# A change to a kernel

A Trainium2 kernel in raw Bass. Each change is traced through the code before it is run; then its result is given, and at the end why.

## The inputs

From the reference program:

~~~python
kernel_name = 'mk_adaln_ffn_d1_seqx_r2_35e75b'
~~~

The reference program's inputs, by name, type and shape:

~~~text
x: float32 [2, 2048, 512]
cond_1024: float32 [2, 512]
L0_cond_Wq: float32 [512, 512]
L0_cond_bq: float32 [512]
L0_cond_Wk: float32 [512, 512]
L0_cond_bk: float32 [512]
L0_cond_Wv: float32 [512, 512]
L0_cond_bv: float32 [512]
L0_cond_Wo: float32 [512, 512]
L0_cond_bo: float32 [512]
L0_ffn_wqkv: float32 [2, 512, 1536]
L0_ffn_q_scale: float32 [2, 64]
L0_ffn_k_scale: float32 [2, 64]
L0_ffn_wo: float32 [2, 512, 512]
L0_ffn_ln_g: float32 [2, 512]
L0_ffn_ln_b: float32 [2, 512]
L0_ffn_w1: float32 [2, 512, 2730]
L0_ffn_b1: float32 [2, 2730]
L0_ffn_w2: float32 [2, 1365, 512]
L0_ffn_b2: float32 [2, 512]
~~~

## The kernel

This version passes the check below. Parts that the changes do not touch are left out, as marked.

~~~python
from collections import namedtuple
from contextlib import ExitStack
import numpy as np
import concourse.bass as bass
from concourse import mybir
F32 = mybir.dt.float32
F32R = mybir.dt.float32r
I32 = mybir.dt.int32
ALU = mybir.AluOpType
ACT = mybir.ActivationFunctionType
AX_X = mybir.AxisListType.X
P = 128
QUAD = 4
RSQRT_SEED = float(0x5F3759DF)
RSQRT_SEED_OF_NEGATIVE_HALF = RSQRT_SEED - float(1 << 30) - float(1 << 22)
MASKED = -1.0e37
START = 1
Heads = namedtuple("Heads", "h k q body")
Loads = namedtuple("Loads", "h stage rope scales masks body")
def rope_tables(n, dim, window):
    half = np.arange(0, dim, 2, dtype=np.float32)
    inv_freq = (np.float32(1.0) / np.power(np.float32(10000.0), half / np.float32(dim))).astype(np.float32)
# ... lines 23 to 32 left out
def band_masks():
    i = np.arange(P)[:, None]
    j = np.arange(3 * P)[None, :] - 2 * P
    seen = (j <= i) & (j >= i - 2 * P)
    rows = [np.where(seen & (j >= lowest), 0.0, MASKED) for lowest in (0, -P, -2 * P)]
    return np.stack(rows, axis=1).astype(np.float32)
def adaln_ffn_program(nc, x, cond, wqT, bq, wk, bk, wvT, bv, woT, bo,
                      wqkv, q_scale, k_scale, wo, ln_g, ln_b, w1, b1, w2, b2, out):
    B, N, D = x.shape
    L, _, QKV = wqkv.shape
    HD = q_scale.shape[1]
    INNER = QKV // 3
    H = INNER // HD
    HID = w2.shape[1]
    CH = 16
    CHD = D // CH
    KT_ = D // P
    PAIRS = INNER // P
    TB = N // P
    TILES = B * TB
    BLOCKS = TILES // QUAD
    BPB = TB // QUAD
    HM = -(-HID // P)
    ROWS = [min(P, HID - m * P) for m in range(HM)]
    WIN = 3
    SLOTS = QUAD + WIN - 1
    HALF = D // 2
    BROWS = N + 1
    SROWS = B * BROWS
    CA = CH // 2
    CW = CA + HALF + CA
# ... lines 64 to 71 left out
    x_in = nc.dram_tensor("x_layer_in", (SROWS, D), F32).ap()
    x_mid = nc.dram_tensor("x_after_attention", (SROWS, D), F32).ap()
# ... lines 74 to 77 left out
    def sem(name):
        sems.append(ctx.enter_context(nc.semaphore(name)))
        return sems[-1]
    def sb_in(stack):
        return lambda name, shape, dt=F32: stack.enter_context(nc.sbuf_tensor(name, shape, dt))
    def pair(sb, name, shape):
        return sb(name + "_hi", shape, F32R), sb(name + "_lo", shape, F32R)
    with ctx:
# ... lines 86 to 89 left out
        bank = [ctx.enter_context(nc.psum_tensor(f"bank{i}", [P, 512], F32)) for i in range(5)]
        pt_banks = ctx.enter_context(nc.psum_tensor("bank56", [P, 2, 512], F32))
        bank += [pt_banks[:, 0, :], pt_banks[:, 1, :]]
        bank += [ctx.enter_context(nc.psum_tensor("bank7", [P, 512], F32))]
# ... lines 94 to 190 left out
        started = ctx.enter_context(nc.semaphore("started"))
# ... lines 192 to 199 left out
        c_ctx_set = sem("c_ctx_set"); c_ctxT_mm = sem("c_ctxT_mm"); c_ctxT_hi = sem("c_ctxT_hi")
        c_ctxT_lo = sem("c_ctxT_lo"); c_o_mm = sem("c_o_mm"); c_o_set = sem("c_o_set")
        c_stored = [sem(f"c_stored{i}") for i in range(2)]
        a_const_in = sem("a_const_in"); a_scale_in = sem("a_scale_in"); a_rope_in = sem("a_rope_in")
# ... lines 204 to 229 left out
        f_u_hi = sem("f_u_hi"); f_u_lo = sem("f_u_lo"); f_w2_mm = sem("f_w2_mm"); f_res_step = sem("f_res_step")
        f_out_set = sem("f_out_set"); f_stored = [sem(f"f_stored{i}") for i in range(QUAD)]
        a_over = sem("a_over")
        STEPS = range(-1, TILES + 1)
        W_ORDER = (1, 0, 2, 3)
        GROUPS = PAIRS // 2
        NORM_STEPS = 14
# ... lines 237 to 242 left out
        SPLIT_BY_ACT = 3
        FHTS = BLOCKS * KT_
        LAST = BLOCKS - 1
        def row_of(block, tile):
            return (block * QUAD + tile) * P + block // BPB
        def res_steps(n, j):
            done = n * QUAD + j + 1
            return done + max(0, done - (L - 1) * BLOCKS * QUAD)
        def row_of_tile(x):
            return x * P + x // TB
        def here(x):
            return 0 <= x < TILES
        def load_shifted(sp, src, dst, row, done):
            sp.dma_start(dst[:, 0:HALF], src[bass.ds(row + 1, P), 0:HALF]).then_inc(done, 16)
            sp.dma_start(dst[:, HALF:D], src[bass.ds(row, P), HALF:D]).then_inc(done, 16)
        def load_shifted_block(eng, src, dst, row, done):
            for half, first in ((slice(0, HALF), row + 1), (slice(HALF, D), row)):
                eng.dma_start(dst[:, :, half], src[bass.ds(first, QUAD * P), half].rearrange("(j p) d -> p j d", p=P))\
                   .then_inc(done, 16)
        def stage_up(eng, l, m):
            for side in range(2):
                c0 = side * HID + m * P
                eng.dma_start(f_stage1[:, m % 2, side, :, 0:ROWS[m]],
                              w1[bass.ds(l, 1), :, c0:c0 + ROWS[m]].rearrange("a (k p) n -> p (a k) n", p=P))\
                   .then_inc(f_stage1_in[m % 2], 16)
        def stage_down(eng, l, m):
            eng.dma_start(f_stage2[0:ROWS[m], m % 2, :],
                          w2[bass.ds(l, 1), m * P:m * P + ROWS[m], :].rearrange("a p n -> (a p) n"))\
               .then_inc(f_stage2_in[m % 2], 16)
        T01, T23 = -1, -2
        SLOT = {0: 0, 1: 1, 2: 2, 3: 3, 4: 4, 5: 5, T01: 6, 6: 7, T23: 8, 7: 9, 8: 10, 9: 11, 10: 12}
        assert HM == 11 and BLOCKS % 2 == 0
        def pair_of(u, what, end):
            return 4 + 2 * (((what if end else SLOT[what]) + u * len(SLOT)) % 2)
        def waits_end(eng):
            eng.sem_inc(waits_over[eng.engine], 1)
        def three_passes(pe, dst, w, m, start, stop):
            pe.matmul(dst, w[0], m[0], start=start, stop=False)
            pe.matmul(dst, w[0], m[1], start=False, stop=False)
            return pe.matmul(dst, w[1], m[0], start=False, stop=stop)
# ... lines 283 to 285 left out
        def _(sp):
            def condition(loads):
                def store(t):
                    sp.wait_ge(c_o_set, START + t + 1)
                    sp.dma_start(x_in[row_of_tile(t) + 1:row_of_tile(t) + 1 + P, :], out_tiles[:, t % 2, :])\
                      .then_inc(c_stored[t % 2], 16)
# ... lines 292 to 340 left out
                def load_h(x):
                    if x >= QUAD:
                        sp.wait_ge(a_hT_mm, START + l * TILES + x - QUAD + 1)
                    load_shifted(sp, x_in, a_h[:, x % QUAD, :], row_of_tile(x), a_h_in[x % QUAD])
                def load_res(x):
                    if x >= 2:
                        sp.wait_ge(a_out_set, START + l * TILES + x - 1)
                    sp.dma_start(a_res[:, x % 2, :], x_in[row_of_tile(x) + 1:row_of_tile(x) + 1 + P, :])\
                      .then_inc(a_res_in[x % 2], 16)
                def store(x):
                    sp.wait_ge(a_out_set, START + l * TILES + x + 1)
                    sp.dma_start(x_mid[row_of_tile(x) + 1:row_of_tile(x) + 1 + P, :], out_tiles[:, x % 2, :])\
                      .then_inc(a_stored[x % 2], 16)
                def carry(blk):
                    g = l * TILES + (blk + 1) * QUAD
                    for done in (a_KT_hi, a_KT_lo, a_V_hi, a_V_lo):
                        sp.wait_ge(done, START + g)
                    waits_end(sp)
                    sp.wait_ge(a_PV_mm[1], START + (g - 2) * GROUPS)
                    for part in range(2):
                        keys, values = a_KT[part][:].bitcast(F32), a_V[:].bitcast(F32)
                        sp.dma_start(keys[:, :, 0:2 * P], keys[:, :, QUAD * P:SLOTS * P]).then_inc(a_carried, 16)
                        sp.dma_start(values[:, part, :, :, :], values[:, QUAD + part, :, :, :]).then_inc(a_carried, 16)
                def load_stage(n):
                    c = W_ORDER[n]
                    src = wqkv[bass.ds(l, 1), :, c * INNER:(c + 1) * INNER] if c < 3 else wo[bass.ds(l, 1), :, :]
                    if n >= 2:
                        sp.wait_ge(a_w_lo, START + 4 * l + n - 1)
                    sp.dma_start(a_stage[n % 2][:], src.rearrange("a (k p) n -> p (a k) n", p=P))\
                      .then_inc(a_stage_in[n % 2], 16)
                def load_rope():
                    sp.dma_start(a_rope[:], rope_dram.rearrange("p (t c d) -> p t c d", t=TB, c=4)).then_inc(a_rope_in, 16)
                def load_scales():
                    for w, v in ((0, q_scale), (2, k_scale)):
                        row = v[bass.ds(l, 1), :]
                        sp.dma_start(a_qk_scale[:, w, :], row.to_broadcast([P, HD])).then_inc(a_scale_in, 16)
                        sp.dma_start(a_qk_scale[:, w + 1, 0:HD // 2],
                                     row[:, HD // 2:HD].to_broadcast([P, HD // 2])).then_inc(a_scale_in, 16)
                        sp.dma_start(a_qk_scale[:, w + 1, HD // 2:HD],
                                     row[:, 0:HD // 2].to_broadcast([P, HD // 2])).then_inc(a_scale_in, 16)
                def load_masks():
                    sp.dma_start(a_masks[:], mask_dram.rearrange("p (v n) -> p v n", v=3)).then_inc(a_const_in, 16)
# ... lines 383 to 411 left out
            def feed(l, loads):
# ... lines 413 to 422 left out
                sp.sem_inc(a_over, 1)
                for w, v in ((0, ln_g), (1, ln_b)):
                    sp.dma_start(f_ln[:, w, :], v[bass.ds(l, 1), :].rearrange("a (k p) -> p (a k)", p=P)).then_inc(f_small_in, 16)
                for m in range(HM):
                    if m >= 2:
                        sp.wait_ge(f_w1_hi, START + HM * l + m - 1)
                        sp.wait_ge(f_w1_lo, START + HM * l + m - 1)
                        sp.wait_ge(f_w2_hi, START + HM * l + m - 1)
                        sp.wait_ge(f_w2_lo, START + HM * l + m - 1)
                    if m >= 2:
                        stage_up(sp, l, m)
                        stage_down(sp, l, m)
                    if m == 0:
                        for side in range(2):
                            c0 = side * HID
                            sp.dma_start(f_b1[:, side, 0:HM - 1],
                                         b1[bass.ds(l, 1), c0:c0 + (HM - 1) * P].rearrange("a (m p) -> p (a m)", p=P))\
                              .then_inc(f_small_in, 16)
                            sp.dma_start(f_b1[0:ROWS[-1], side, HM - 1:HM],
                                         b1[bass.ds(l, 1), c0 + (HM - 1) * P:c0 + HID].rearrange("a p -> p a"))\
                              .then_inc(f_small_in, 16)
                        sp.dma_start(f_b2[:], b2[bass.ds(l, 1), :].to_broadcast([P, D])).then_inc(f_small_in, 16)
                for blk in range(0, BLOCKS):
                    n = l * BLOCKS + blk
                    for j in range(QUAD):
                        sp.wait_ge(f_stored[j], START + n * 16)
                        sp.dma_start(f_res[:, j, :], x_mid[bass.ds(row_of(blk, j) + 1, P), :])\
                          .then_inc(f_res_in[j], 16)
                    for j in range(QUAD if l == L - 1 else 0):
                        sp.wait_ge(f_res_step, START + res_steps(n, j - 2) if j >= 2 else START + res_steps(n - 1, QUAD - 1))
                        sp.dma_start(f_x[:, j % 2, :], x_rows[bass.ds((blk * QUAD + j) * P, P), :])\
                          .then_inc(f_x_in[j % 2], 16)
                    if blk == LAST and loads:
                        for done in (f_hT_mm, f_hT_hi, f_hT_lo):
                            sp.wait_ge(done, START + (l + 1) * FHTS)
                        sp.wait_ge(f_w1_lo, START + (l + 1) * HM)
                        sp.wait_ge(f_w2_lo, START + (l + 1) * HM)
                        waits_end(sp)
                        loads.stage(0)
                        loads.stage(1)
                        loads.scales()
                        for x in range(QUAD):
                            loads.h(x)
                        sp.wait_ge(f_g_mm, START + n * HM + 2)
                        loads.rope()
                        loads.stage(2)
                        loads.stage(3)
                        sp.wait_ge(f_w2_mm, START + n * HM + 8)
                        loads.masks()
                    for j in range(QUAD):
                        sp.wait_ge(f_out_set, START + n * QUAD + j + 1)
                        if l < L - 1:
                            sp.dma_start(x_in[bass.ds(row_of(blk, j) + 1, P), :], f_res[:, j, :])\
                              .then_inc(f_stored[j], 16)
                        else:
                            sp.dma_start(out_rows[bass.ds((blk * QUAD + j) * P, P), :], f_res[:, j, :])\
                              .then_inc(f_stored[j], 16)
            now = attention(0)
            condition(now)
            for l in range(0, L):
                now.body()
                now = attention(l + 1) if l + 1 < L else None
                feed(l, now)
            for i in range(QUAD):
                sp.wait_ge(f_stored[i], START + L * (BLOCKS * 16))
        @block.tensor
        def _(pe):
            def transpose_tile(dst, src):
                for k in range(KT_):
                    mm = pe.transpose(dst[:, k * P:(k + 1) * P], src[:, k * P:(k + 1) * P], ident[:])
                return mm
            def condition(heads):
                pe.wait_ge(zero_set, START + 1)
                def warm_up(count):
                    for _ in range(count):
                        pe.matmul(bank[0][:], zero[:, 0:P], zero[:], start=True, stop=True)
                warm_up(7)
                pe.wait_ge(c_cond_in, START + 16)
                pe.wait_ge(c_wq_in, START + KT_ * 16)
                for m in range(KT_):
                    for k in range(KT_):
                        mm = pe.matmul(bank[6][:, m * B:(m + 1) * B], c_wq[:, k, m * P:(m + 1) * P], c_cond[:, k, :],
                                       start=(k == 0), stop=(k == KT_ - 1))
                mm.then_inc(c_q_mm, 1)
                pe.wait_ge(ident_in, START + 16)
                pe.wait_ge(c_x_in[0], START + 16)
                transpose_tile(bank[7], c_x[:, 0, :]).then_inc(c_xT_mm, 1)
                pe.wait_ge(c_q_set, START + 2)
                pe.wait_ge(c_wk_in, START + 16)
                for k in range(KT_):
                    for m in range(KT_):
                        mm = pe.matmul(bank[1][:, k * B * CH:(k + 1) * B * CH], c_wk[:, m, k * P:(k + 1) * P],
                                       c_qblk[:, m, :, :].rearrange("p b h -> p (b h)"),
                                       start=(m == 0), stop=(m == KT_ - 1))
                pe.wait_ge(c_bk_set, START + 1)
                for m in range(KT_):
                    mm = pe.matmul(bank[2][:, 0:B * CH], c_bk_wide[:, m, :],
                                   c_qblk[:, m, :, :].rearrange("p b h -> p (b h)"),
                                   start=(m == 0), stop=(m == KT_ - 1))
                mm.then_inc(c_A_mm, 1)
                pe.wait_ge(started, 1)
                def x_T(t):
                    pe.wait_ge(c_x_in[t % QUAD], START + (t // QUAD + 1) * 16)
                    pe.wait_ge(c_xT_lo, START + t)
                    transpose_tile(bank[6], c_x[:, t % QUAD, :]).then_inc(c_xT_mm, 1)
                def v(t):
                    b = t // TB
                    pe.wait_ge(c_xT_hi, START + t + 1)
                    pe.wait_ge(c_xT_lo, START + t + 1)
                    if t >= 2:
                        pe.wait_ge(c_ctx_set, START + t - 1)
                    if t == 0:
                        pe.wait_ge(c_Ab_hi, START + 1)
                        pe.wait_ge(c_Ab_lo, START + 1)
                        pe.wait_ge(c_wvo_hi, START + 1)
                        pe.wait_ge(c_wvo_lo, START + 1)
                    for half in range(2):
                        for k in range(KT_):
                            mm = three_passes(pe, bank[2 + 2 * (t % 2) + half][:, 0:CA + HALF],
                                              [c_xT[i][:, t % 2, k, :] for i in range(2)],
                                              [c_wv[i][:, k, half, b * CA:b * CA + CA + HALF] for i in range(2)],
                                              k == 0, k == KT_ - 1)
                        mm.then_inc(c_v_mm, 1)
                def ctx_T(t):
                    pe.wait_ge(c_ctx_set, START + t + 1)
                    pe.wait_ge(c_ctxT_lo, START + t)
                    transpose_tile(bank[7], c_ctx[:, t % 2, :]).then_inc(c_ctxT_mm, 1)
                def o(t):
                    pe.wait_ge(c_ctxT_hi, START + t + 1)
                    pe.wait_ge(c_ctxT_lo, START + t + 1)
                    if t == 0:
                        pe.wait_ge(c_wvo_hi, START + 2)
                        pe.wait_ge(c_wvo_lo, START + 2)
                    if t >= 2:
                        pe.wait_ge(c_o_set, START + t - 1)
                    for k in range(KT_):
                        mm = three_passes(pe, bank[t % 2][:], [c_ctxT[i][:, t % 2, k, :] for i in range(2)],
                                          [c_wo[i][:, k, :] for i in range(2)], k == 0, k == KT_ - 1)
                    mm.then_inc(c_o_mm, 1)
                for t in range(TILES):
                    if t + 1 < TILES:
                        x_T(t + 1)
                    v(t)
                    if t >= 1:
                        ctx_T(t - 1)
                    if t >= 2:
                        o(t - 2)
                pe.wait_ge(c_xT_lo, START + TILES)
                heads.h()
                o(TILES - 2)
                ctx_T(TILES - 1)
                pe.wait_ge(c_ctxT_lo, START + TILES)
                heads.k()
                o(TILES - 1)
                heads.q()
            def attention(l):
                G = l * TILES
                def h_T(x):
                    pe.wait_ge(a_h_in[x % QUAD], START + (l * BLOCKS + x // QUAD + 1) * 32)
                    if x == 1:
                        pe.wait_ge(a_hT_lo, START + G + 1)
                    if x == 2:
                        pe.wait_ge(a_hT_lo, START + G + 2)
                    if x >= 3:
                        pe.wait_ge(a_PT_lo, START + (G + x - 3) * PAIRS + 2)
                    transpose_tile(h_turn, a_h[:, x % QUAD, :]).then_inc(a_hT_mm, 1)
                def q_T(x):
                    pe.wait_ge(a_q_rotated, START + G + x + 1)
                    if x == 0:
                        pe.wait_ge(a_hT_lo, START + G + 2)
                    else:
                        pe.wait_ge(a_PT_lo, START + (G + x - 1) * PAIRS + 2)
                    transpose_tile(q_turn, a_qrot[:]).then_inc(a_QT_mm, 1)
                def k_T(x):
                    pe.wait_ge(a_k_normed, START + G + x + 1)
                    if x >= 2:
                        pe.wait_ge(a_O_sum[1], START + GROUPS * (G + x - 1))
                    transpose_tile(k_turn, a_krot[:]).then_inc(a_KT_mm, 1)
                def project(which, x, dst, done):
                    if x == 0:
                        pe.wait_ge(a_w_lo, START + 4 * l + W_ORDER.index(which) + 1)
                    for k in range(KT_):
                        mm = three_passes(pe, dst[:], [a_hT[i][:, x % 2, k, :] for i in range(2)],
                                          [a_w[which][i][:, k, :] for i in range(2)], k == 0, k == KT_ - 1)
                    mm.then_inc(done, 1)
                def k_project(x):
                    pe.wait_ge(a_hT_hi, START + G + x + 1)
                    pe.wait_ge(a_hT_lo, START + G + x + 1)
                    if x == 1:
                        pe.wait_ge(a_V_lo, START + G + 1)
                    if x >= 2:
                        pe.wait_ge(a_O_sum[0], START + GROUPS * (G + x - 2) + 1)
                    project(1, x, work, a_k_mm)
                def q_project(x):
                    if x == 0:
                        pe.wait_ge(a_k_copied, START + G + 1)
                        pe.wait_ge(a_k_squared, START + G + 1)
                    else:
                        pe.wait_ge(a_hT_hi, START + G + x + 1)
                        pe.wait_ge(a_hT_lo, START + G + x + 1)
                    if x >= 2:
                        pe.wait_ge(a_S_masked, START + (G + x - 2) * H + H // 2 + 1)
                    project(0, x, q_work(x), a_q_mm)
                def v_project(x):
                    if x == 0:
                        pe.wait_ge(a_q_copied, START + G + 1)
                        pe.wait_ge(a_q_squared, START + G + 1)
                        pe.wait_ge(f_u_raw, START + l * BLOCKS * HM)
                    elif x == 1:
                        pe.wait_ge(a_k_copied, START + G + 2)
                        pe.wait_ge(a_k_squared, START + G + 2)
                    else:
                        pe.wait_ge(a_O_sum[0], START + GROUPS * (G + x - 1))
                    project(2, x, work, a_v_mm)
                def project_out(x):
                    pe.wait_ge(a_O_hi, START + GROUPS * (G + x + 1))
                    pe.wait_ge(a_O_lo, START + GROUPS * (G + x + 1))
                    if here(x + 1):
                        pe.wait_ge(a_S_masked, START + (G + x + 2) * H + (1 if here(x + 2) else 0))
                    if x == 0:
                        pe.wait_ge(a_w_lo, START + 4 * l + 4)
                    for k in range(PAIRS):
                        mm = three_passes(pe, out_work[:], [a_OT[i][:, k, :] for i in range(2)],
                                          [a_w[3][i][:, k, :] for i in range(2)], k == 0, k == PAIRS - 1)
                    mm.then_inc(a_wo_mm, 1)
                def scores(x, g):
                    j = x % QUAD
                    if g == 0:
                        if x == 0:
                            pe.wait_ge(a_carry_zero, START + 4 * l + 4)
                            if l == 0:
                                pe.wait_ge(c_o_set, START + TILES)
                            else:
                                pe.wait_ge(f_out_set, START + l * BLOCKS * QUAD)
                        elif j == 0:
                            pe.wait_ge(a_carried, START + (l * (BLOCKS - 1) + x // QUAD) * 64)
                        for ready in (a_QT_hi, a_QT_lo, a_KT_hi, a_KT_lo):
                            pe.wait_ge(ready, START + G + x + 1)
                    pe.wait_ge(a_S_masked, START + (G + x) * H + g * H // 2)
                    for i in (2 * g, 2 * g + 1):
                        if i == 3 and x >= 2:
                            pe.wait_ge(a_out_set, START + G + x - 1)
                        if i == 1 and here(x + 1):
                            pe.wait_ge(a_q_copied, START + G + x + 2)
                            pe.wait_ge(a_q_squared, START + G + x + 2)
                        for step, (q_part, k_part) in enumerate(((0, 0), (0, 1), (1, 0))):
                            for odd in range(2):
                                r = slice(odd * HD, odd * HD + HD)
                                mm = pe.matmul(score_bank(2 * i + odd)[:, 0:WIN * P], a_QT[q_part][r, x % 2, i, :],
                                               a_KT[k_part][r, i, j * P:(j + WIN) * P], start=(step == 0), stop=(step == 2))
                                if step == 2:
                                    mm.then_inc(a_S_mm, 1)
                def p_T(x, i):
                    pe.wait_ge(a_P_set, START + (G + x) * H + 2 * i + 2)
                    pe.wait_ge(a_PT_lo, START + (G + x) * PAIRS + i)
                    if i == 2:
                        if here(x + 1):
                            pe.wait_ge(a_QT_lo, START + G + x + 2)
                        if here(x + 3):
                            pe.wait_ge(a_hT_lo, START + G + x + 4)
                    if i == 0 and x == 0:
                        pe.wait_ge(a_hT_lo, START + G + 3)
                    for odd in range(2):
                        for kb in range(WIN):
                            mm = pe.transpose(pt_banks[:, odd, kb * P:(kb + 1) * P],
                                              a_P[:, (2 * i + odd) % 4, kb * P:(kb + 1) * P], ident[:])
                    mm.then_inc(a_PT_mm, 1)
                def pv(x, g):
                    if g == 0:
                        pe.wait_ge(a_V_hi, START + G + x + 1)
                        pe.wait_ge(a_V_lo, START + G + x + 1)
                        if here(x + 1):
                            pe.wait_ge(a_V_lo, START + G + x + 2)
                    elif here(x + 2):
                        pe.wait_ge(a_k_copied, START + G + x + 3)
                        pe.wait_ge(a_k_squared, START + G + x + 3)
                    pe.wait_ge(a_PT_hi, START + (G + x) * PAIRS + 2 * g + 2)
                    pe.wait_ge(a_PT_lo, START + (G + x) * PAIRS + 2 * g + 2)
                    for odd in range(2):
                        pe.wait_ge(a_O_sum[odd], START + GROUPS * (G + x) + g)
                        if odd == 1 and g == 0 and here(x + 1):
                            pe.wait_ge(a_KT_lo, START + G + x + 2)
                        for i in range(2):
                            for kb in range(WIN):
                                mm = pe.matmul(o_banks[odd][:, i * 2 * P:(i + 1) * 2 * P],
                                               a_V[:, x % QUAD + kb, 4 * g + 2 * i + odd, :, :].rearrange("p c d -> p (c d)"),
                                               a_PT[:, 2 * i + odd, kb, :, :].rearrange("p c n -> p (c n)"),
                                               start=(kb == 0), stop=(kb == WIN - 1))
                        mm.then_inc(a_PV_mm[odd], 1)
                def head_h():
                    h_T(0)
                def head_k():
                    h_T(1)
                    k_project(0)
                def head_q():
                    q_project(0)
                def body():
                    for t in STEPS:
                        if here(t - 1):
                            pv(t - 1, 1)
                        if here(t):
                            scores(t, 1)
                            p_T(t, 0)
                        if here(t + 1):
                            v_project(t + 1)
                        if here(t):
                            p_T(t, 1)
                        if here(t + 1):
                            k_T(t + 1)
                        if here(t + 2):
                            q_project(t + 2)
                        if here(t + 1):
                            q_T(t + 1)
                        if here(t + 3):
                            h_T(t + 3)
                        if here(t):
                            pv(t, 0)
                        if here(t + 1):
                            scores(t + 1, 0)
                        if here(t):
                            p_T(t, 2)
                        if here(t + 2):
                            k_project(t + 2)
                        if here(t):
                            p_T(t, 3)
                        if here(t - 1):
                            project_out(t - 1)
                return Heads(head_h, head_k, head_q, body)
            def feed(l, heads):
                def h_T(k, dst):
                    for j in range(QUAD):
                        mm = pe.transpose(dst[:, j * P:(j + 1) * P], f_h[:, j, k * P:(k + 1) * P], ident[:])
                    mm.then_inc(f_hT_mm, 1)
                pe.wait_ge(f_h_normed, START + (l * BLOCKS + 1) * QUAD)
                for k in range(KT_):
                    h_T(k, bank[4 + k])
                def one_block(blk, u):
                    n = l * BLOCKS + blk
                    nh = l * FHTS + (blk + 1) * KT_
                    end = blk == LAST and heads is None
                    after = heads if blk == LAST else None
                    def up(m):
                        if m == 0:
                            pe.wait_ge(f_hT_hi, START + nh)
                            pe.wait_ge(f_hT_lo, START + nh)
                        if m >= 2:
                            pe.wait_ge(f_u_raw, START + n * HM + (m if m in (6, 7) and not end else m - 1))
                        if m == 8 and blk < LAST:
                            pe.wait_ge(f_hT_raw, START + nh + KT_)
                        if m == 8 and after:
                            pe.wait_ge(a_hT_lo, START + (l + 1) * TILES + 2)
                            pe.wait_ge(a_q_copied, START + (l + 1) * TILES + 1)
                            pe.wait_ge(a_q_squared, START + (l + 1) * TILES + 1)
                        for which, dst, done in ((0, pair_of(u, m, end), f_a_mm), (1, pair_of(u, m, end) + 1, f_g_mm)):
                            pe.wait_ge(f_w1_hi, START + l * HM + m + 1)
                            pe.wait_ge(f_w1_lo, START + l * HM + m + 1)
                            for k in range(KT_):
                                mm = three_passes(pe, bank[dst][0:ROWS[m], :],
                                                  [f_w1[m][i][:, which, k, :] for i in range(2)],
                                                  [f_hT[u][i][:, k, :] for i in range(2)], k == 0, k == KT_ - 1)
                            mm.then_inc(done, 1)
                    def next_h_T(k):
                        if k == 0:
                            pe.wait_ge(f_h_normed, START + (l * BLOCKS + blk + 2) * QUAD)
                            pe.wait_ge(f_u_raw, START + n * HM + 5)
                        else:
                            pe.wait_ge(f_hT_raw, START + nh + 2)
                        h_T(k, bank[pair_of(u, T01 if k == 0 else T23, False)])
                        h_T(k + 1, bank[pair_of(u, T01 if k == 0 else T23, False) + 1])
                    def down(m):
                        pe.wait_ge(f_u_hi, START + n * HM + m + 1)
                        pe.wait_ge(f_u_lo, START + n * HM + m + 1)
                        pe.wait_ge(f_w2_hi, START + l * HM + m + 1)
                        pe.wait_ge(f_w2_lo, START + l * HM + m + 1)
                        for j in range(QUAD):
                            if m == 0:
                                pe.wait_ge(f_out_set, START + n * QUAD)
                            mm = three_passes(pe, bank[j][:],
                                              [f_u[i][0:ROWS[m], m % 2, j * P:(j + 1) * P] for i in range(2)],
                                              [f_w2[m][i][0:ROWS[m], :] for i in range(2)], m == 0, m == HM - 1)
                        mm.then_inc(f_w2_mm, 1)
                    for m in range(HM):
                        up(m)
                        if 1 <= m < HM - 1:
                            down(m - 1)
                        if m == 5 and blk < LAST:
                            next_h_T(0)
                        if m == 6 and blk < LAST:
                            next_h_T(2)
                        if m == 5 and after:
                            pe.wait_ge(f_u_raw, START + n * HM + 5)
                            after.h()
                        if m == 6 and after:
                            after.k()
                        if m == 7 and after:
                            after.q()
                    down(HM - 2)
                    down(HM - 1)
                for two in range(0, BLOCKS // 2):
                    one_block(two * 2, 0)
                    one_block(two * 2 + 1, 1)
            now = attention(0)
            condition(now)
            for l in range(0, L):
                now.body()
                now = attention(l + 1) if l + 1 < L else None
                feed(l, now)
        @block.scalar
        def _(act):
            def condition(heads):
                act.dma_start(c_wk[:], wk.rearrange("(k p) n -> p k n", p=P)).then_inc(c_wk_in, 16)
                act.dma_start(c_bk[:], bk.rearrange("(k p) -> p k", p=P)).then_inc(c_bk_in, 16)
                act.wait_ge(zero_set, START + 1)
                act.activation(c_table[:], zero[:, 0:1], ACT.Copy)
                act.wait_ge(started, 1)
                act.wait_ge(c_xT_mm, START + 1)
                act.activation(c_xT[0][:, 0, :, :], bank[7][:].rearrange("p (k n) -> p k n", k=KT_),
                               ACT.Copy).then_inc(c_xT_hi, 1)
                for n, (raw_in, parts) in enumerate(((c_wv_in, None), (c_wo_in, None))):
                    act.wait_ge(raw_in, START + 16)
                    if n == 0:
                        for half in range(2):
                            cp = act.activation(c_wv[0][:, :, half, CA:CA + HALF],
                                                c_wv_raw[:, :, half * HALF:(half + 1) * HALF], ACT.Copy)
                    else:
                        act.wait_ge(c_A_set, START + 1)
                        for b in range(B):
                            for half in range(2):
                                a_part = act.activation(c_wv[0][:, :, half, b * (CA + HALF):b * (CA + HALF) + CA],
                                                        c_A[:, :, b * CH + half * CA:b * CH + (half + 1) * CA], ACT.Copy)
                        a_part.then_inc(c_Ab_hi, 1)
                        cp = act.activation(c_wo[0][:], c_wo_raw[:], ACT.Copy)
                    cp.then_inc(c_wvo_hi, 1)
                def x_T(t):
                    act.wait_ge(c_xT_mm, START + t + 1)
                    if t >= 2:
                        act.wait_ge(c_v_mm, START + 2 * (t - 1))
                    act.activation(c_xT[0][:, t % 2, :, :], bank[6][:].rearrange("p (k n) -> p k n", k=KT_),
                                   ACT.Copy).then_inc(c_xT_hi, 1)
                def ctx_T(t):
                    act.wait_ge(c_ctxT_mm, START + t + 1)
                    if t >= 2:
                        act.wait_ge(c_o_mm, START + t - 1)
                    act.activation(c_ctxT[0][:, t % 2, :, :], bank[7][:].rearrange("p (k n) -> p k n", k=KT_),
                                   ACT.Copy).then_inc(c_ctxT_hi, 1)
                for t in range(TILES):
                    if t + 1 < TILES:
                        x_T(t + 1)
                    if t >= 1:
                        ctx_T(t - 1)
                heads.h()
                ctx_T(TILES - 1)
                heads.k()
                heads.q()
            def attention(l):
                G = l * TILES
                quarters = lambda ap: ap.rearrange("p (k n) -> p k n", k=4)
                def square(which, x):
                    act.wait_ge((a_q_mm, a_k_mm)[which], START + G + x + 1)
                    act.wait_ge(a_ss_set, START + 2 * (G + x) + (which if x else 1 - which))
                    act.activation(a_sq[:], (q_work(x), work)[which][:], ACT.Square).then_inc((a_q_squared, a_k_squared)[which], 1)
                def q_copy(x):
                    act.wait_ge(a_q_rotated, START + G + x)
                    act.activation(a_qraw[:], q_work(x)[:], ACT.Copy).then_inc(a_q_copied, 1)
                def k_copy(x):
                    act.wait_ge(a_k_mm, START + G + x + 1)
                    act.wait_ge(a_k_rotated, START + G + x)
                    act.activation(a_kraw[:], work[:], ACT.Copy).then_inc(a_k_copied, 1)
                def h_T(x):
                    act.wait_ge(a_hT_mm, START + G + x + 1)
                    act.activation(a_hT[0][:, x % 2, :, :], quarters(h_turn[:]), ACT.Copy).then_inc(a_hT_hi, 1)
                def q_T(x):
                    act.wait_ge(a_QT_mm, START + G + x + 1)
                    act.activation(a_QT[0][:, x % 2, :, :], quarters(q_turn[:]), ACT.Copy).then_inc(a_QT_hi, 1)
                def k_T(x):
                    slot = x % QUAD + WIN - 1
                    act.wait_ge(a_KT_mm, START + G + x + 1)
                    act.activation(a_KT[0][:, :, slot * P:(slot + 1) * P], quarters(k_turn[:]), ACT.Copy).then_inc(a_KT_hi, 1)
                def value(x):
                    if x == 0 and l == 0:
                        act.wait_ge(c_o_set, START + TILES)
                    act.wait_ge(a_v_mm, START + G + x + 1)
                    act.activation(a_V[:, x % QUAD + WIN - 1, :, 0, :], work[:].rearrange("p (h d) -> p h d", h=H), ACT.Copy).then_inc(a_V_hi, 1)
                def o_copy(x, g, odd):
                    if x == 0 and g == 0 and odd == 0:
                        for j in range(QUAD):
                            act.wait_ge(f_stored[j], START + l * (BLOCKS * 16))
                    own = slice(odd * HD, odd * HD + HD)
                    act.wait_ge(a_PV_mm[odd], START + GROUPS * (G + x) + g + 1)
                    act.wait_ge(a_O_lo, START + GROUPS * (G + x - 1) + g + 1)
                    act.activation(a_O[own, 2 * g:2 * g + 2, :], o_parts(odd)[0:HD, :, 0, :], ACT.Copy).then_inc(a_O_copied, 1)
                def o_hi(x, g):
                    for odd in range(2):
                        act.wait_ge(a_O_sum[odd], START + GROUPS * (G + x) + g + 1)
                    if x > 0:
                        act.wait_ge(a_wo_mm, START + G + x)
                    act.activation(a_OT[0][:, 2 * g:2 * g + 2, :], a_O[:, 2 * g:2 * g + 2, :], ACT.Copy).then_inc(a_O_hi, 1)
                def normalize(x, i):
                    act.wait_ge(a_inv_set, START + (G + x) * PAIRS + i + 1)
                    for h in (2 * i, 2 * i + 1):
                        act.activation(a_P[:, h % 4, :], a_P[:, h % 4, :], ACT.Copy, scale=a_inv[:, x % 2, h:h + 1])\
                           .then_inc(a_P_set, 1)
                def exp(x, h):
                    act.wait_ge(a_S_masked, START + (G + x) * H + h + 1)
                    if x > 0 or h >= 4:
                        act.wait_ge(a_PT_mm, START + (G + x) * PAIRS + h // 2 - 1)
                    act.activation(a_P[:, h % 4, :], a_S[h % 2][:], ACT.Exp, bias=a_bias[:, h % 2:h % 2 + 1],
                                   scale=-1.0, accum_out=a_sum[:, x % 2, h:h + 1]).then_inc(a_exp, 1)
                def p_T(x, i):
                    act.wait_ge(a_PT_mm, START + (G + x) * PAIRS + i + 1)
                    act.activation(a_PT[:, 2 * (i % 2):2 * (i % 2) + 2, :, 0, :],
                                   pt_banks[:, :, 0:WIN * P].rearrange("p h (k n) -> p h k n", k=WIN), ACT.Copy).then_inc(a_PT_hi, 1)
                def head_h():
                    h_T(0)
                def head_k():
                    h_T(1)
                    k_copy(0)
                    square(1, 0)
                def head_q():
                    square(0, 0)
                    q_copy(0)
                def body():
                    for t in STEPS:
# ... lines 946 to 963 left out
                        if here(t + 1):
                            k_T(t + 1)
                        if here(t + 2):
                            square(0, t + 2)
# ... lines 968 to 1015 left out
                    def h_T(k):
                        act.wait_ge(f_hT_raw, START + l * FHTS + (blk + 1) * KT_ + k + 1)
                        if k == 0:
                            act.wait_ge(f_g_mm, START + n * HM)
                        act.activation(f_hT[1 - u][0][:, k, :], f_hraw[:, k % 2, :], ACT.Copy).then_inc(f_hT_hi, 1)
# ... lines 1021 to 1051 left out
        def _(dve):
            def condition(heads):
# ... lines 1054 to 1084 left out
                def x_T(t):
                    dve.wait_ge(c_xT_hi, START + t + 1)
                    dve.tensor_tensor(c_xT[1][:, t % 2, :, :], bank[6][:].rearrange("p (k n) -> p k n", k=KT_),
                                      c_xT[0][:, t % 2, :, :], ALU.subtract).then_inc(c_xT_lo, 1)
# ... lines 1089 to 1113 left out
                def ctx_T(t):
                    dve.wait_ge(c_ctxT_hi, START + t + 1)
                    dve.tensor_tensor(c_ctxT[1][:, t % 2, :, :], bank[7][:].rearrange("p (k n) -> p k n", k=KT_),
                                      c_ctxT[0][:, t % 2, :, :], ALU.subtract).then_inc(c_ctxT_lo, 1)
                def o(t):
                    dve.wait_ge(c_o_mm, START + t + 1)
                    dve.wait_ge(c_stored[t % 2], START + t // 2 * 16)
                    dve.tensor_tensor(out_tiles[:, t % 2, :], bank[t % 2][:], c_bo[:], ALU.add).then_inc(c_o_set, 1)
                for t in range(TILES):
                    if t + 1 < TILES:
# ... lines 1124 to 1139 left out
            def attention(l):
                G = l * TILES
                quarters = lambda ap: ap.rearrange("p (k n) -> p k n", k=4)
                def sums(which, x):
                    dve.wait_ge((a_q_squared, a_k_squared)[which], START + G + x + 1)
                    dve.wait_ge(a_norms_set, START + G + x)
                    dve.tensor_reduce(a_ss[:, which * H:(which + 1) * H], a_sq[:].rearrange("p (h d) -> p h d", d=HD),
                                      AX_X, ALU.add).then_inc(a_ss_set, 1)
                def k_norm(x):
                    dve.wait_ge(a_rs_step, START + (G + x + 1) * NORM_STEPS)
                    dve.wait_ge(a_k_rotated, START + G + x + 1)
                    heads = a_krot[:].rearrange("p (h d) -> p h d", h=H)
                    dve.tensor_tensor(heads, heads, a_rs[:, H:2 * H].unsqueeze(2).to_broadcast([P, H, HD]), ALU.mult)\
                       .then_inc(a_k_normed, 1)
                def h_T(x):
                    dve.wait_ge(a_hT_hi, START + G + x + 1)
                    dve.tensor_tensor(a_hT[1][:, x % 2, :, :], quarters(h_turn[:]), a_hT[0][:, x % 2, :, :], ALU.subtract)\
                       .then_inc(a_hT_lo, 1)
                def q_T(x):
                    dve.wait_ge(a_QT_hi, START + G + x + 1)
                    dve.tensor_tensor(a_QT[1][:, x % 2, :, :], quarters(q_turn[:]), a_QT[0][:, x % 2, :, :], ALU.subtract).then_inc(a_QT_lo, 1)
                def k_T(x):
                    slot = x % QUAD + WIN - 1
                    dve.wait_ge(a_KT_hi, START + G + x + 1)
                    dve.tensor_tensor(a_KT[1][:, :, slot * P:(slot + 1) * P], quarters(k_turn[:]),
                                      a_KT[0][:, :, slot * P:(slot + 1) * P], ALU.subtract).then_inc(a_KT_lo, 1)
                def value(x):
                    slot = x % QUAD + WIN - 1
                    dve.wait_ge(a_V_hi, START + G + x + 1)
                    dve.tensor_tensor(a_V[:, slot, :, 1, :], work[:].rearrange("p (h d) -> p h d", h=H), a_V[:, slot, :, 0, :],
                                      ALU.subtract).then_inc(a_V_lo, 1)
# ... lines 1171 to 1183 left out
                def inverse(x, i):
                    dve.wait_ge(a_exp, START + (G + x) * H + 2 * i + 2)
                    dve.reciprocal(a_inv[:, x % 2, 2 * i:2 * i + 2], a_sum[:, x % 2, 2 * i:2 * i + 2]).then_inc(a_inv_set, 1)
                def p_T(x, i):
                    r = slice(2 * (i % 2), 2 * (i % 2) + 2)
                    dve.wait_ge(a_PT_hi, START + (G + x) * PAIRS + i + 1)
                    dve.tensor_tensor(a_PT[:, r, :, 1, :], pt_banks[:, :, 0:WIN * P].rearrange("p h (k n) -> p h k n", k=WIN),
                                      a_PT[:, r, :, 0, :], ALU.subtract).then_inc(a_PT_lo, 1)
                def o_sum(x, g, odd):
                    done = 2 * (GROUPS * (G + x) + g) + odd + 1
                    own = slice(odd * HD, odd * HD + HD)
                    total = a_O[own, 2 * g:2 * g + 2, :]
                    dve.wait_ge(a_O_copied, START + done)
                    dve.tensor_tensor(total, o_parts(odd)[0:HD, :, 1, :], total, ALU.add).then_inc(a_O_part, 1)
                    dve.wait_ge(a_O_part, START + done)
                    dve.tensor_tensor(total, o_parts(odd)[HD:P, :, 0, :], total, ALU.add).then_inc(a_O_sum[odd], 1)
                def result(x):
                    dve.wait_ge(a_wo_mm, START + G + x + 1)
                    dve.wait_ge(a_res_in[x % 2], START + (l * (TILES // 2) + x // 2 + 1) * 16)
                    dve.wait_ge(a_stored[x % 2], START + (l * (TILES // 2) + x // 2) * 16)
                    dve.tensor_tensor(out_tiles[:, x % 2, :], out_work[:], a_res[:, x % 2, :], ALU.add).then_inc(a_out_set, 1)
                def head_h():
                    h_T(0)
                def head_k():
                    h_T(1)
                    sums(1, 0)
                def head_q():
                    sums(0, 0)
                def body():
                    for t in STEPS:
# ... lines 1214 to 1235 left out
                        if here(t + 1):
                            k_T(t + 1)
                            q_T(t + 1)
                        if here(t + 3):
# ... lines 1240 to 1262 left out
            def feed(l, heads):
                LN = 15 + 2 * QUAD
                def step(k, base, ins):
                    ins.then_inc(f_ln_step, 1)
                    dve.wait_ge(f_ln_step, START + base + k + 1)
                def normalize(count):
                    statistics(count)
                    scale(count)
# ... lines 1271 to 1289 left out
                def scale(count):
                    for j in range(QUAD):
                        dve.tensor_scalar(f_h[:, j, :], f_h[:, j, :], f_mv[:, j, 0:1], f_rs[:, 1, j:j + 1],
                                          ALU.subtract, ALU.mult).then_inc(f_h_normed, 1)
                def h_T_raw(count, src, k):
                    dve.wait_ge(f_hT_mm, START + count + 1)
                    if k >= 2:
                        dve.wait_ge(f_hT_lo, START + count - 1)
                    dve.tensor_scalar(f_hraw[:, k % 2, :], src[:], f_ln[:, 0, k:k + 1], f_ln[:, 1, k:k + 1],
                                      ALU.mult, ALU.add).then_inc(f_hT_raw, 1)
                def h_T_lo(count, k, buf):
                    dve.wait_ge(f_hT_hi, START + count + 1)
                    dve.tensor_tensor(f_hT[buf][1][:, k, :], f_hraw[:, k % 2, :], f_hT[buf][0][:, k, :], ALU.subtract)\
                       .then_inc(f_hT_lo, 1)
# ... lines 1304 to 1311 left out
                def one_block(blk, u):
# ... lines 1313 to 1326 left out
                    def residual(j):
                        dve.wait_ge(f_res_in[j], START + (n + 1) * 16)
                        if l == L - 1:
                            dve.wait_ge(f_x_in[j % 2], START + (blk * 2 + j // 2 + 1) * 16)
                            dve.tensor_tensor(f_res[:, j, :], f_x[:, j % 2, :], f_res[:, j, :], ALU.add).then_inc(f_res_step, 1)
                            dve.wait_ge(f_res_step, START + res_steps(n, j) - 1)
                        dve.tensor_tensor(f_res[:, j, :], f_res[:, j, :], f_b2[:], ALU.add).then_inc(f_res_step, 1)
                    def result(j):
                        dve.wait_ge(f_w2_mm, START + (n + 1) * HM)
                        dve.wait_ge(f_res_step, START + res_steps(n, j))
                        dve.tensor_tensor(f_res[:, j, :], bank[j][:], f_res[:, j, :], ALU.add).then_inc(f_out_set, 1)
                    def next_h_T(k, what):
                        for i in range(2):
                            h_T_raw(nh + k + i, bank[pair_of(u, what, False) + i], k + i)
                        for i in range(2):
                            h_T_lo(nh + k + i, k + i, 1 - u)
# ... lines 1343 to 1376 left out
        def _(pool):
            def attention(l):
                G = l * TILES
# ... lines 1380 to 1382 left out
                def step(k, base, ins):
                    ins.then_inc(a_rs_step, 1)
                    pool.wait_ge(a_rs_step, START + base + k + 1)
# ... lines 1386 to 1403 left out
                def o_lo(x, g):
                    pool.wait_ge(a_O_hi, START + GROUPS * (G + x) + g + 1)
                    pool.tensor_tensor(a_OT[1][:, 2 * g:2 * g + 2, :], a_O[:, 2 * g:2 * g + 2, :], a_OT[0][:, 2 * g:2 * g + 2, :],
                                       ALU.subtract).then_inc(a_O_lo, 1)
                def rotate_q(x):
                    pool.wait_ge(a_q_copied, START + G + x + 1)
                    pool.wait_ge(a_k_rotated, START + G + max(x, 1))
                    pool.wait_ge(a_QT_mm, START + G + x)
                    pool.tensor_tensor(halves(a_tmp[:]), halves(a_qraw[:])[:, :, ::-1, :], table(x, 1), ALU.mult)\
                        .then_inc(a_qrot_step, 1)
                    pool.tensor_tensor(halves(a_qrot[:]), halves(a_qraw[:]), table(x, 0), ALU.mult).then_inc(a_qrot_step, 1)
                    pool.wait_ge(a_qrot_step, START + 2 * (G + x) + 2)
                    pool.tensor_tensor(a_qrot[:], a_qrot[:], a_tmp[:], ALU.add).then_inc(a_q_rotated, 1)
                def rotate_k(x):
                    pool.wait_ge(a_k_copied, START + G + x + 1)
                    pool.wait_ge(a_q_rotated, START + G + (x + 1 if x else 0))
                    pool.wait_ge(a_KT_mm, START + G + x)
                    pool.tensor_tensor(halves(a_tmp[:]), halves(a_kraw[:])[:, :, ::-1, :], table(x, 3), ALU.mult)\
                        .then_inc(a_krot_step, 1)
                    pool.tensor_tensor(halves(a_krot[:]), halves(a_kraw[:]), table(x, 2), ALU.mult).then_inc(a_krot_step, 1)
                    pool.wait_ge(a_krot_step, START + 2 * (G + x) + 2)
                    pool.tensor_tensor(a_krot[:], a_krot[:], a_tmp[:], ALU.add).then_inc(a_k_rotated, 1)
# ... lines 1426 to 1448 left out
                def clear_carry():
                    if l == 0:
                        pool.wait_ge(c_o_set, START + TILES)
                    else:
                        pool.wait_ge(f_w2_mm, START + l * BLOCKS * HM)
                        pool.wait_ge(f_out_set, START + l * BLOCKS * QUAD)
                    for part in range(2):
                        pool.memset(a_KT[part][:].bitcast(F32)[:, :, 0:2 * P], 0.0).then_inc(a_carry_zero, 1)
                        pool.memset(a_V[:].bitcast(F32)[:, part, :, :, :], 0.0).then_inc(a_carry_zero, 1)
# ... lines 1458 to 1506 left out
_INS = ["x", "cond_1024", "L0_cond_Wq", "L0_cond_bq", "L0_cond_Wk", "L0_cond_bk", "L0_cond_Wv", "L0_cond_bv",
        "L0_cond_Wo", "L0_cond_bo", "L0_ffn_wqkv", "L0_ffn_q_scale", "L0_ffn_k_scale", "L0_ffn_wo", "L0_ffn_ln_g",
        "L0_ffn_ln_b", "L0_ffn_w1", "L0_ffn_b1", "L0_ffn_w2", "L0_ffn_b2"]
_TRANSPOSED = ("L0_cond_Wq", "L0_cond_Wv", "L0_cond_Wo")
def kernel(**inputs):
# ... lines 1512 to 1515 left out
    for name in _INS:
# ... lines 1517 to 1521 left out
        args.append(nc.dram_tensor(f"in_{name}", a.shape, mybir.dt.from_np(a.dtype), kind="ExternalInput").ap())
    shape = tuple(np.asarray(inputs["x"]).shape)
    args.append(nc.dram_tensor("out", shape, F32, kind="ExternalOutput").ap())
# ... lines 1525 to 1528 left out
~~~

## The check

Each version is built for the chip and then run in the instruction-level simulator with its race detector on. The run must end, and the outputs must be finite and agree with the reference within bounds. A version can fail by a data race, a semaphore race, a deadlock, NaN or inf, wrong values, a read of memory that it has not written, or a refusal by the build. The simulator fills memory that was never written with NaN and refuses most reads of bytes that still belong to an earlier tile.

## Change 1, to the kernel above

~~~diff
--- before.py
+++ after.py
@@ -620,6 +620,10 @@
                     else:
                         pe.wait_ge(a_hT_hi, START + G + x + 1)
                         pe.wait_ge(a_hT_lo, START + G + x + 1)
+                    if x == 1 and l == 0:
+                        pe.wait_ge(c_o_set, START + TILES)
+                    elif x == 1:
+                        pe.wait_ge(f_out_set, START + l * BLOCKS * QUAD)
                     if x >= 2:
                         pe.wait_ge(a_S_masked, START + (G + x - 2) * H + H // 2 + 1)
                     project(0, x, q_work(x), a_q_mm)
@@ -727,11 +731,10 @@
                             v_project(t + 1)
                         if here(t):
                             p_T(t, 1)
-                        if here(t + 1):
-                            k_T(t + 1)
                         if here(t + 2):
                             q_project(t + 2)
                         if here(t + 1):
+                            k_T(t + 1)
                             q_T(t + 1)
                         if here(t + 3):
                             h_T(t + 3)
~~~

### Trace

1. Hunk one, in `q_project(x)` on the tensor queue: for `x == 1` it adds a wait on `c_o_set >= START + TILES` when `l == 0`, otherwise on `f_out_set >= START + l * BLOCKS * QUAD`. Hunk two, in the tensor `body()`: `k_T(t + 1)` moves from before to after `q_project(t + 2)`. This touches `k_turn`, `q_work`, `a_krot`, `a_KT_mm`, `a_q_mm`.

2. First trip, t = -1. Before: `v_project(0)`, `k_T(0)`, `q_project(1)`, `q_T(0)`. After: `v_project(0)`, `q_project(1)`, `k_T(0)`, `q_T(0)`. `k_T(0)` waits `a_k_normed >= START + G + 1`, and `q_project(1)` used to inherit that. It is signalled by `k_norm(0)` in the vector engine's body, behind the earlier phase's bank reads. The Trainium skill on PSUM says VectorE's queue is strict FIFO, but issue order alone is not the protection to rely on.

3. Does `q_project(1)` now overwrite a bank still being read? The bank table is left out. `scores(x, g)` at `i == 1` waits `a_q_copied >= START + G + x + 2`, so `q_work` for x >= 1 appears to share a score bank. `scores(0, 0)` protects the score banks with the same `c_o_set` or `f_out_set` counts.

4. Do those counts cover the old readers? At l = 0, `o(t)` on the vector engine reads `bank[t % 2]` and increments `c_o_set` once per tile; START + TILES means the final read completed. Earlier context reads of banks 2 to 5 feed the `ctx_T` and `o` chain. At l = 1, `result(j)` reads `bank[j]`, four per block, so START + BLOCKS * 4 is the last read of layer 0. The added waits replace the lost transitive order.

5. Could `q_work(1)` instead be `k_turn`? Then the old order would have written it immediately after `k_T(0)`, without any wait for `a_KT_lo`, while the scalar and vector copies read it. That contradicts a clean starting kernel. `q_work(0)` uses `work`, as its wait on `a_k_copied` and the `a_q_copied` wait in `v_project(0)` indicate.

6. Can the new waits block forever? `c_o_set` at TILES needs `o(TILES - 1)`, issued by the tensor engine in `condition` before `heads.q()`. `f_out_set` needs `f_w2_mm >= START + (n + 1) * HM`, whose last `down(HM - 1)` is issued in `feed` before the next body. `residual` needs loads issued before the sync queue's final `f_out_set` waits. None needs `q_project(1)` or `k_T(0)`.

7. Middle trip, t = 3: `q_project(5)` waits `a_S_masked >= START + (G + 3) * H + 5` before `k_T(4)` is issued. Might the vector engine wait for `k_T(4)` before that mask? Its `k_T(4)` and `q_T(4)` stand adjacent. In the old code tensor `q_T(4)` already followed `q_project(5)`, so that mask had to precede vector `q_T(4)`, and therefore precedes adjacent `k_T(4)`. No new cycle.

8. The same question on the scalar queue: `k_T(t + 1)` stands immediately before `square(0, t + 2)`. The latter needs `a_q_mm` from `q_project(t + 2)`, so every exponential needed by its mask already precedes `square`, and thus the adjacent `k_T`. On Pool, `rotate_k(x)` waits `a_KT_mm >= START + G + x`, meaning `k_T(x - 1)`. For x = t + 1 that is the previous trip's transpose. No cycle closes there.

9. Does `q_project(t + 2)` lose protection for larger x? At x = 2, `scores(0, 0)` has waited `a_q_copied` and `a_q_squared` at START + G + 2, so `q_work(1)` was read. The five-head mask wait stays. `a_hT` waits stay explicit and its slot is x % 2, unchanged.

10. Does the late `k_T` race? Its own waits on `a_k_normed` and, for x >= 2, `a_O_sum[1]` move along. Readers wait `a_KT_mm`, and `pv(x, 0)` still waits `a_KT_lo` for the next tile. Last trips: t = TILES - 2 has no `q_project` but still runs `k_T(TILES - 1)`; t = TILES - 1 runs neither. Counts are unchanged.

11. In the printed lines `c_o_set` and `f_out_set` each have one incrementing engine and rising thresholds. Printed lines show no clear beside the new waits; the closing lines are left out.

12. The riskiest new access is `q_project(1)` writing its bank without `a_k_normed`; the added `c_o_set` and `f_out_set` waits close it. The omitted bank table and engine bodies leave some doubt. The forecast is a pass.

Verdict before the run: it passes the check (chance of passing: 88 in 100).

### Result

The version passed the check. It also gave the right result on a Trainium2 chip.

## Why change 1 passed

A near version failed with a data race:

~~~text
PsumBankConflict: PSUM bank conflict (core 0): DVE READ(bank2) and the earlier PE WRITE(bank2) both use PSUM bank 2, partitions 0-31, and nothing orders them: the earlier instruction is PE instruction #9023 and engine DVE is only synchronized with PE instructions through #9003.
Prior Instruction I-13139 :  PE Matmult out=[dt.float32@bank2_set:[[512, 128], [1, 512]]] in=[dt.float32r@a_wq_lo_set+1024:[[2048, 128], [1, 512]], dt.float32r@a_hT_hi_set+768:[[1024, 128], [1, 128]]] start_tensor_calc=False stop_tensor_calc=False tile_size=(128, 128) tile_position=(0, 0) 
[cut]
~~~

From that version to this one:

~~~diff
--- before.py
+++ after.py
@@ -621,4 +621,8 @@
                         pe.wait_ge(a_hT_hi, START + G + x + 1)
                         pe.wait_ge(a_hT_lo, START + G + x + 1)
+                    if x == 1 and l == 0:
+                        pe.wait_ge(c_o_set, START + TILES)
+                    elif x == 1:
+                        pe.wait_ge(f_out_set, START + l * BLOCKS * QUAD)
                     if x >= 2:
                         pe.wait_ge(a_S_masked, START + (G + x - 2) * H + H // 2 + 1)
~~~

The riskiest place is `q_project(1)`, the first projection into its PSUM bank after the previous phase. The move puts it ahead of `k_T(0)`, so it no longer inherits `a_k_normed`, which the vector engine signals after the last `result(j)` reads.

The near version has the move but lacks the two added waits. Its message shows PE writing bank2 from `a_hT_hi_set+768` and `a_wq_lo_set+1024`: tile slot 1, k = 2, second pass, so `q_project(1)`. That is the 8th of its 12 matmuls. With the 12 of `v_project(0)`, the count back from #9023 puts #9003 at the last matmul of `down(HM - 1)`, the one that releases `result`. The DVE read is therefore likely `result(2)` on `bank[j][:]` at a layer boundary.

The deciding rule is the message's: two engines may not use one PSUM bank and quadrant with nothing ordering them. The Trainium skill's PSUM page makes that a real collision when the two engines access it at the same time. Here `pe.wait_ge(f_out_set, START + l * BLOCKS * QUAD)` requires every `result` of the earlier layers to finish. In the starting kernel the earlier `k_T(0)` supplied this order. At l = 0 the added wait is on `c_o_set`, which counts the `o(t)` reads of `bank[t % 2]`, not of bank2.

The trace in hindsight. The forecast was right. Step 4 decided it: four `result` increments per block make START + BLOCKS * 4 the last read of layer 0, which is what the `f_out_set` wait demands before `q_project(1)`. Steps 3 and 5 inferred the bank of `q_work(1)` from waits, since the bank table is left out; the message now names bank2. Steps 2, 7 and 8 leaned on partly printed vector, scalar and Pool bodies, and step 11 on left-out lines; the pass shows no deadlock and no semaphore race there.

To carry over. When a tensor-engine operation is moved ahead of a neighbour, list the waits it inherited from that neighbour, and check that the first write to each reused PSUM bank still waits for the previous phase's last reader, at every layer boundary.
